# Attention readout: the low-part context product reduced to two half-height matmuls, with new row layouts for the split softmax weights and the context

A Trainium2 kernel in raw Bass, reviewed for correctness before it was run.

## The reference

~~~python
import numpy as np
import jax
import jax.numpy as jnp
def _softmax(x, axis=-1):
    return jax.nn.softmax(x, axis=axis)
def _gelu(x):
    return jax.nn.gelu(x, approximate=True)
def _silu(x):
    return jax.nn.silu(x)
def _sigmoid(x):
    return jax.nn.sigmoid(x)
def _layernorm(x, axis=-1, eps=1e-05):
    m = jnp.mean(x, axis=axis, keepdims=True)
    v = jnp.var(x, axis=axis, keepdims=True)
    return (x - m) / jnp.sqrt(v + eps)
def _scatter_add(tgt, idx, src, axis=0):
    return tgt.at[idx].add(src)
def _segment_sum(src, seg, n):
    return jax.ops.segment_sum(src, seg, n)
kernel_name = 'mk_xattn_ffn_d1_seqx_r2_228e2e'
def setup_inputs(seed: int=0):
    np.random.seed(seed)
    _w = jnp.asarray
    def _rec_inputs():
        import jax
        import jax.numpy as jnp
        _rk = jax.random.key(seed)
        x = -0.000125 + 0.9999 * jax.random.normal(jax.random.fold_in(_rk, 1), (8, 1024, 1024), jnp.float32)
        _lenS = 1024 - jax.random.randint(jax.random.fold_in(_rk, 7), (8,), 0, max(1, 1024 // 4) + 1, jnp.int32)
        _lenS2 = 64 - jax.random.randint(jax.random.fold_in(_rk, 8), (8,), 0, max(1, 64 // 4) + 1, jnp.int32)
        _ctx_2048P = jax.random.normal(jax.random.fold_in(_rk, 11), (8, 16, 1024), jnp.float32)
        _ctx_2048c = jax.random.dirichlet(jax.random.fold_in(_rk, 511), 0.3 * jnp.ones((16,), jnp.float32), (8, 64))
        _ctx_2048t = jnp.einsum('bsk,bkd->bsd', _ctx_2048c, _ctx_2048P)
        _ctx_2048t = _ctx_2048t * jax.lax.rsqrt(jnp.mean(jnp.square(_ctx_2048t)) + 1e-12) * 0.953939
        ctx_2048 = -0.000514642 + 1.00011 * (_ctx_2048t + 0.3 * jax.random.normal(jax.random.fold_in(_rk, 611), (8, 64, 1024), jnp.float32))
        _validS = jnp.arange(1024)[None, :] < _lenS[:, None]
        _validS2 = jnp.arange(64)[None, :] < _lenS2[:, None]
        _causal = jnp.tril(jnp.ones((1024, 1024), dtype=bool))
        mask_BxS2_bk0 = jnp.logical_not(jnp.broadcast_to(_validS2[:, :], (8, 64)))
        return (x, ctx_2048, mask_BxS2_bk0)
    x, ctx_2048, mask_BxS2_bk0 = _rec_inputs()
    def _L0_xattn_setup():
        import jax, jax.numpy as jnp
        import numpy as np
        key = jax.random.key(seed)
        k1, k2, k3 = jax.random.split(key, 3)
        B, S, D, M = (8, 1024, 1024, 128)
        hidden_states = jax.random.normal(k1, (B, S, D), dtype=jnp.float32)
        memory_tokens = jax.random.normal(k2, (B, M, D), dtype=jnp.float32)
        memory_mask = jax.random.randint(k3, (B, M), 0, 2).astype(jnp.bool_)
        return {'hidden_states': hidden_states, 'memory_tokens': memory_tokens, 'memory_mask': memory_mask}
    _L0_xattn_all = _L0_xattn_setup()
    _L0_xattn_in = {k: v for k, v in _L0_xattn_all.items() if k in ()}
    del _L0_xattn_all
    def _L0_ffn_setup():
        import jax, jax.numpy as jnp
        import numpy as np
        NUM_EXPERTS = 8
        RANK = 16
        TOP_K = 2
        SCALING = 32.0 / RANK
        IN_F = 1024
        OUT_F = 1024
        key = jax.random.key(seed)
        k1, k2, k3, k4, k5 = jax.random.split(key, 5)
        B, T = (4, 1024)
        x = jax.random.normal(k1, (B, T, IN_F), dtype=jnp.float32)
        bound_w = 1.0 / np.sqrt(IN_F)
        weight = jax.random.uniform(k2, (OUT_F, IN_F), jnp.float32, -bound_w, bound_w)
        lora_A = jax.random.uniform(k3, (NUM_EXPERTS, RANK, IN_F), jnp.float32, -bound_w, bound_w)
        lora_B = 0.02 * jax.random.normal(k4, (NUM_EXPERTS, OUT_F, RANK), dtype=jnp.float32)
        router_w = jax.random.uniform(k5, (NUM_EXPERTS, IN_F), jnp.float32, -bound_w, bound_w)
        return {'x': x, 'weight': weight, 'lora_A': lora_A, 'lora_B': lora_B, 'router_w': router_w}
    _L0_ffn_all = _L0_ffn_setup()
    _L0_ffn_in = {k: v for k, v in _L0_ffn_all.items() if k in ('weight', 'lora_A', 'lora_B', 'router_w')}
    del _L0_ffn_all
    return {'x': x, 'ctx_2048': ctx_2048, 'mask_BxS2_bk0': mask_BxS2_bk0, 'L0_ffn_weight': _L0_ffn_in['weight'], 'L0_ffn_lora_A': _L0_ffn_in['lora_A'], 'L0_ffn_lora_B': _L0_ffn_in['lora_B'], 'L0_ffn_router_w': _L0_ffn_in['router_w']}
def reference(x, ctx_2048, mask_BxS2_bk0, L0_ffn_weight, L0_ffn_lora_A, L0_ffn_lora_B, L0_ffn_router_w):
    import jax
    import jax.numpy as jnp
    def _L0_xattn_ref(hidden_states, memory_tokens, memory_mask):
        import jax, jax.numpy as jnp
        import numpy as np
        B, S, D = hidden_states.shape
        scale = 1.0 / jnp.sqrt(jnp.asarray(D, hidden_states.dtype))
        scores = jnp.einsum('bsd,bmd->bsm', hidden_states, memory_tokens) * scale
        neg_inf = jnp.asarray(-1e+30, scores.dtype)
        scores = jnp.where(memory_mask[:, None, :], scores, neg_inf)
        attn = jax.nn.softmax(scores, axis=-1)
        readout = jnp.einsum('bsm,bmd->bsd', attn, memory_tokens)
        valid_b = jnp.any(memory_mask, axis=-1)
        out = jnp.where(valid_b[:, None, None], readout, jnp.zeros_like(readout))
        return out
    def _L0_ffn_ref(x, weight, lora_A, lora_B, router_w):
        import jax, jax.numpy as jnp
        import numpy as np
        NUM_EXPERTS = 8
        RANK = 16
        TOP_K = 2
        SCALING = 32.0 / RANK
        IN_F = 1024
        OUT_F = 1024
        B, T, D = x.shape
        N = B * T
        base = jnp.einsum('btd,od->bto', x, weight)
        logits = jnp.einsum('btd,ed->bte', x, router_w)
        probs = jax.nn.softmax(logits, axis=-1)
        topk_vals, topk_idx = jax.lax.top_k(probs, TOP_K)
        topk_vals = topk_vals / topk_vals.sum(axis=-1, keepdims=True)
        w_dense = jnp.zeros((N, NUM_EXPERTS), dtype=x.dtype).at[jnp.arange(N)[:, None], topk_idx.reshape(N, TOP_K)].set(topk_vals.reshape(N, TOP_K))
        x_flat = x.reshape(N, D)
        Ax = jnp.einsum('nd,erd->ner', x_flat, lora_A)
        expert_out = jnp.einsum('ner,ne,eor->no', Ax, w_dense, lora_B) * SCALING
        return base + expert_out.reshape(B, T, OUT_F)
    x = x + _L0_xattn_ref(_layernorm(x, axis=-1), ctx_2048, mask_BxS2_bk0)
    x = x + _L0_ffn_ref(_layernorm(x, axis=-1), L0_ffn_weight, L0_ffn_lora_A, L0_ffn_lora_B, L0_ffn_router_w)
    return x
_drawn_inputs = setup_inputs
def setup_inputs(seed=0):
    import zlib
    import numpy as np
    out = dict(_drawn_inputs(seed))
    spreads = {}
    factors = {}
    for name, (base, spread) in spreads.items():
        noise = np.random.default_rng([zlib.crc32(name.encode()), seed]).standard_normal(out[name].shape)
        drawn = base * np.exp(spread * noise) if base else spread * noise
        out[name] = jnp.asarray(drawn.astype(out[name].dtype))
    for name, factor in factors.items():
        out[name] = (out[name] * factor).astype(out[name].dtype)
    return out
~~~

## The kernel before

This version passed the check below.

Parts that the change does not touch are left out, as marked.

~~~python
import concourse.bass as bass
from concourse import mybir
from contextlib import ExitStack
def xattn_lora_moe_kernel(
    nc: bass.Bass,
    x_in: bass.AP,
    xT_in: bass.AP,
    ctx_in: bass.AP,
    ctxT_in: bass.AP,
    wT_in: bass.AP,
    bT_in: bass.AP,
    out: bass.AP,
):
    f32 = mybir.dt.float32
    f32r = mybir.dt.float32r
    u8 = mybir.dt.uint8
    u32 = mybir.dt.uint32
    ALU = mybir.AluOpType
    ACT = mybir.ActivationFunctionType
    AX = mybir.AxisListType
    P = 128
    NT, _, D = x_in.shape
    NB, _, _, M = ctxT_in.shape
    ER, O = bT_in.shape
    WC = wT_in.shape[2]
    LR = WC - O
    E = LR - ER
    R = ER // E
    C = D // P
    HC = C // 2
    H = 512
    TPB = NT // NB
    CW = ctx_in.shape[2]
    T2 = 2 * P
    XS = 8
    XF = 4
    XA = 5
    Q = 4
    QP = P // Q
    DQ = D // Q
    EQ = E // Q
    TS = 2
    QS = Q // TS
    EPS = 1e-5
    SCALING = 2.0
    SCALE = float(D) ** -0.5
    MASKED = 1e30
    assert D == 2 * H and O == 2 * H and M * 2 == P and ER == P and TPB % XS == 0
    SIDE = WC // 48 * 16
    W0 = O - 2 * SIDE
    WP = -(-WC // 16) * 16
    GROUPS = [(2 * SIDE, W0 + LR), (0, SIDE), (SIDE, SIDE)]
    OUTS = [(0, W0), (W0, SIDE), (W0 + SIDE, SIDE)]
    G = len(GROUPS)
    WPARTS = 4
    CP = C // WPARTS
    LAST = (NB - 1, TPB - 1)
# ... lines 58 to 68 left out
    def pairs(tile, per, more=0):
        b, j = tile
        return b * (TPB // 2 * per) + (j // 2 * per + more)
    stack = ExitStack()
    with stack:
        def sb(name, shape, dt=f32):
            return stack.enter_context(nc.sbuf_tensor(name, shape, dt))
        def ps(name, shape):
            return stack.enter_context(nc.psum_tensor(name, shape, f32))
        def sem(name):
            return stack.enter_context(nc.semaphore(name))
# ... lines 80 to 84 left out
        b_raw = w_raw[1][:, 0:3, :].rearrange("p c n -> p (c n)")[:, 0:O]
        ctxT = sb("ctxT", [P, C, 2 * M], f32r)
        ctx_hi = sb("ctx_hi", [P, D], f32r)
        ctx_lo = sb("ctx_lo", [P, D], f32r)
        ctx_raw = sb("ctx_raw", [P, CW])
        mask_raw = ctx_raw[:, D:CW].bitcast(u8)
        ctxT_raw = sb("ctxT_raw", [P, C, M])
        ctx_sum = sb("ctx_sum", [P, M])
        mask_f = sb("mask_f", [P, M])
        mask_bias = sb("mask_bias", [P, M])
        x_first = sb("x_first", [P, XF, D])
        xn = sb("xn", [P, D])
        xq = sb("xq", [P, Q, DQ])
        xT_raw = sb("xT_raw", [P, 2, 2, C, P])
        xT_parts = sb("xT_parts", [P, 2, 2, C, P], f32r)
        xT_hi = xT_parts[:, 0]
        xT_lo = xT_parts[:, 1]
        sT = sb("sT", [P, T2])
        x2T = sb("x2T", [P, C, P])
        xT2_hi = sb("xT2_hi", [P, 2, C, P], f32r)
        xT2_lo = sb("xT2_lo", [P, 2, C, P], f32r)
        ident = sb("ident", [P, P])
        one_dth = sb("one_dth", [P, P])
        s_part = sb("s_part", [P, M])
        s_all = sb("s_all", [P, M])
        e_all = sb("e_all", [P, M])
        e_split = sb("e_split", [P, 2 * M], f32r)
        eT = sb("eT", [P, P], f32r)
        h = sb("h", [P, ER])
        hT_hi = sb("hT_hi", [P, P], f32r)
        hT_lo = sb("hT_lo", [P, P], f32r)
        any_valid = sb("any_valid", [P, 1])
        iota8 = sb("iota8", [P, E])
        neg_half = sb("neg_half", [P, 1])
        eps_sum = sb("eps_sum", [P, 1])
        neg_mean1 = sb("neg_mean1", [P, 1])
        sum_sq1 = sb("sum_sq1", [P, 1])
        var_eps1 = sb("var_eps1", [P, 1])
        rstd1 = sb("rstd1", [P, 1])
        first_stats1 = sb("first_stats1", [P, 12])
        first_mean_var1 = sb("first_mean_var1", [P, 2])
        stats2 = sb("stats2", [P, 12])
        mean_var2 = sb("mean_var2", [P, 2])
        var_eps2 = sb("var_eps2", [P, 1])
        rstd2 = sb("rstd2", [P, 1])
        neg_mean2 = sb("neg_mean2", [P, 1])
        shift2 = sb("shift2", [P, 1])
        neg_max = sb("neg_max", [P, 1])
        e_sum = sb("e_sum", [P, 1])
        e_inv = sb("e_inv", [P, 1])
        e_scale = sb("e_scale", [P, 1])
        top8 = sb("top8", [P, 8])
        top8_at = sb("top8_at", [P, 8], u32)
        top2_at = sb("top2_at", [P, 2])
        gate_num = sb("gate_num", [P, 1])
        gate_den = sb("gate_den", [P, 1])
        gate_inv = sb("gate_inv", [P, 1])
        gate_b = sb("gate_b", [P, E])
        w_dense = sb("w_dense", [P, E])
        x_rest = [w_raw[0], w_raw[1], w_raw[1], w_raw[1]]
        x_from = [0, 0, D, 2 * D]
        hq = w_raw[0][:, C - 1, 0:P]
        eq = w_raw[0][:, C - 1, P:2 * P]
        e_raw = w_raw[0][:, C - 1, 2 * P:3 * P]
        sq = w_raw[0][:, C - 2, 0:T2]
        s_raw = w_raw[0][:, C - 3, 0:T2].rearrange("p (i k c) -> p i k c", i=Q, k=2)
        base_ps = [[ps(f"base_ps{g}_{k}", [P, H]) for k in range(2 if g == 0 else 1)] for g in range(G)]
        s_ps = ps("s_ps", [P, H])
        h_ps = ps("h_ps", [P, H])
        ro_ps = ps("ro_ps", [P, D])
        st_ps = ro_ps[:, 0:2 * M]
        et_ps = ro_ps[:, H:H + P]
        def x(tile):
            i = slot(tile) - XF
            if i < 0:
                return x_first[:, slot(tile), :]
            return x_rest[i][:, :, :].rearrange("p c n -> p (c n)")[:, x_from[i]:x_from[i] + D]
        def base_bank(tile, g):
            return base_ps[g][tile[1] % len(base_ps[g])]
        def lr_ps(tile):
            return base_bank(tile, 0)[:, W0:W0 + LR]
        def first_x2T(tile, i):
            if tile == (0, 0):
                return base_bank(tile, 1 + i)[:, :]
            return base_bank(tile, 0)[:, :] if i == 0 else h_ps[:, :]
        def first_e(i):
            return e_split[:, :].rearrange("p (r j) -> p j r", j=Q)[:, 2 * i:2 * i + 2, :]
        def by_blocks(t):
            return t.rearrange("p (j r) -> p j r", r=QP)
        def half(t, i):
            return t[:, i * H:(i + 1) * H]
        def in_turn(t):
            return t.rearrange("p (k n) -> p n k", k=2)
        def chunks(t, i):
            return t[:, i * HC:(i + 1) * HC, :].rearrange("p c n -> p (c n)")
        def w_columns(t, g):
            c0, n = GROUPS[g]
            return t[:, :, c0:c0 + n]
        def w_part(t, g, r):
            return w_columns(t, g)[:, r * CP:(r + 1) * CP, :]
        def raw_part(g, r):
            return w_raw[g % 2][:, r * CP:(r + 1) * CP, 0:GROUPS[g][1]]
        x_loaded = [sem(f"x_loaded{s}") for s in range(XS)]
        stored = [sem(f"stored{s}") for s in range(XS)]
        xT_loaded = [[sem(f"xT_loaded{k}_{i}") for i in range(2)] for k in range(2)]
        ctxT_loaded = sem("ctxT_loaded")
        ctxT_rest_loaded = sem("ctxT_rest_loaded")
        xT_rest_loaded = [sem(f"xT_rest_loaded{i}") for i in range(2)]
        x_rest_loaded = [sem(f"x_rest_loaded{i}") for i in range(2)]
        ctx_loaded = sem("ctx_loaded")
        ctx_rest_loaded = sem("ctx_rest_loaded")
        first_ctx_half = sem("first_ctx_half")
        first_xT_half = sem("first_xT_half")
        w_loaded = [[sem(f"w_loaded{g}_{r}") for r in range(WPARTS)] for g in range(G)]
        b_loaded = sem("b_loaded")
        CONSTANTS = E + 4
# ... lines 201 to 205 left out
        w_split = [[sem(f"w_split{g}_{r}") for r in range(WPARTS)] for g in range(G)]
        b_hi_done = sem("b_hi_done")
        b_split = sem("b_split")
        ctx_sum_done = sem("ctx_sum_done")
        ctx_mean_done = sem("ctx_mean_done")
        ctx_centred = sem("ctx_centred")
        ctxT_hi_done = sem("ctxT_hi_done")
        ctxT_split = sem("ctxT_split")
        ctx_hi_done = sem("ctx_hi_done")
        ctx_split = sem("ctx_split")
        mask_step = sem("mask_step")
        ln1_step = sem("ln1_step")
        var_eps1_done = sem("var_eps1_done")
        rstd1_done = sem("rstd1_done")
        xT_hi_done = sem("xT_hi_done")
        xT_split = sem("xT_split")
        first_sT_done = sem("first_sT_done")
        first_sT_copied = sem("first_sT_copied")
        first_ln1_step = sem("first_ln1_step")
        first_xn_half = sem("first_xn_half")
        sT_done = sem("sT_done")
        sT_copied = sem("sT_copied")
        scores_done = sem("scores_done")
        softmax_step = sem("softmax_step")
        exp_done = sem("exp_done")
        e_split_done = sem("e_split_done")
        eT_done = sem("eT_done")
        eT_copied = sem("eT_copied")
        readout_done = sem("readout_done")
        x1_done = sem("x1_done")
        ln2_step = sem("ln2_step")
        rstd2_done = sem("rstd2_done")
        neg_mean2_done = sem("neg_mean2_done")
        shift2_done = sem("shift2_done")
        xn_done = sem("xn_done")
        xq_loaded = sem("xq_loaded")
        x2T_done = sem("x2T_done")
        x2T_hi_done = sem("x2T_hi_done")
        x2T_split = sem("x2T_split")
        lr_done = sem("lr_done")
        router_step = sem("router_step")
        gate_exp_done = sem("gate_exp_done")
        h_done = sem("h_done")
        h_half = sem("h_half")
        hT_done = sem("hT_done")
        hq_done = sem("hq_done")
        eq_done = sem("eq_done")
        e_loaded = sem("e_loaded")
        sq_done = sem("sq_done")
        s_loaded = sem("s_loaded")
        h_loaded = sem("h_loaded")
        hT_hi_done = sem("hT_hi_done")
        hT_split = sem("hT_split")
        base_done = sem("base_done")
        FREE = 2 * G
        out_done = sem("out_done")
        block = stack.enter_context(nc.Block())
        def w_low(engine, g, r):
            engine.wait_ge(w_hi_done[g], r + 1)
            engine.tensor_tensor(w_part(w_lo, g, r), raw_part(g, r), w_part(w_hi, g, r).bitcast(f32),
                                 ALU.subtract).then_inc(w_split[g][r], 1)
        def first_ctx_low(engine, i, done):
            engine.wait_ge(ctx_hi_done, 1)
            engine.tensor_tensor(half(ctx_lo, i), half(ctx_raw, i), half(ctx_hi, i).bitcast(f32),
                                 ALU.subtract).then_inc(done, 1)
        def ctx_low(engine, b):
            engine.wait_ge(ctx_hi_done, b + 1)
            engine.tensor_tensor(ctx_lo[:, :], ctx_raw[:, 0:D], ctx_hi[:, :].bitcast(f32),
                                 ALU.subtract).then_inc(ctx_split, 1)
        @block.sync
        def _(sp):
# ... lines 277 to 325 left out
            def e_exchange(tile):
                sp.wait_ge(eq_done, count(tile, 1, 1 - 5))
                for i in range(Q):
                    sp.dma_start(e_raw[:, i * QP:(i + 1) * QP], eq[i * QP:(i + 1) * QP, :]).then_inc(e_loaded, 16)
            def s_exchange(tile):
                sp.wait_ge(sq_done, pairs(tile, 1, 1 - 3))
                for i in range(Q):
                    sp.dma_start(s_raw[:, i].rearrange("p k c -> p (k c)"),
                                 sq[i * QP:(i + 1) * QP, :]).then_inc(s_loaded, 16)
            def step(tile, first=False):
                b, j = tile
                if exists(after(tile, 2)) and not first:
# ... lines 338 to 431 left out
        def _(act):
            def ctxT_high(b):
                act.wait_ge(ctx_centred, b + 1)
                act.copy(ctxT[:, :, 0:M], ctxT_raw[:, :, :]).then_inc(ctxT_hi_done, 1)
            def ctx_high(b):
                act.wait_ge(ctx_loaded, b * 16 + 16)
                if isinstance(b, int) and b == 0:
                    act.wait_ge(ctx_rest_loaded, 16)
                act.wait_ge(readout_done, count((b, 0), 2))
                act.copy(ctx_hi[:, :], ctx_raw[:, 0:D]).then_inc(ctx_hi_done, 1)
            def norm1_mean(tile):
                b, j = tile
# ... lines 444 to 449 left out
                if not isinstance(b, int) or b > 0 or j > 1:
                    act.wait_ge(x2T_split, count(tile, 2, -4))
                act.activation(junk, xs, ACT.Identity, scale=-1.0 / D, accum_out=neg_mean1[:, :]).then_inc(ln1_step, 1)
            def norm1_squares(tile):
                xs = x(tile)
                junk = x2T[:, :, :].rearrange("p c n -> p (c n)")
                act.wait_ge(ln1_step, count(tile, 2, 1))
                act.activation(junk, xs, ACT.Square, bias=neg_mean1[:, :], accum_out=sum_sq1[:, :]).then_inc(ln1_step, 1)
            def xT_high(tile, i):
                b, j = tile
                k = j // 2 % 2
                act.wait_ge(xT_loaded[k][i], b * (16 * TPB // 4) + 16 * (j // 4 + 1))
                if isinstance(b, int) and tile == (0, 0):
                    act.wait_ge(xT_rest_loaded[i], 16)
                act.wait_ge(sT_done, pairs(tile, 1))
                act.copy(xT_hi[:, i], xT_raw[:, k, i]).then_inc(xT_hi_done, 1)
            def sT_copy(tile):
                act.wait_ge(sT_done, pairs(tile, 1, 1))
                act.wait_ge(scores_done, count(tile, 1))
                act.copy(sT[:, :], s_ps[:, 0:T2]).then_inc(sT_copied, 1)
            def softmax_exp(tile):
                act.wait_ge(softmax_step, count(tile, 5, 3))
                if turned_on_pe(tile, 6):
                    act.wait_ge(eT_done, count(tile, 1))
                else:
                    act.wait_ge(eq_done, count(tile, 1, -5))
                act.activation(e_all[:, :], s_all[:, :], ACT.Exp, bias=neg_max[:, :],
                               accum_out=e_sum[:, :]).then_inc(exp_done, 1)
                act.activation(e_split[:, 0:M], s_all[:, :], ACT.Exp, bias=neg_max[:, :]).then_inc(exp_done, 1)
            def eT_copy(tile):
                act.wait_ge(e_loaded, count(tile, 16 * Q, 16 * Q * (1 - 5)))
                act.wait_ge(readout_done, count(tile, 2))
                act.copy(eT[:, :], e_raw).then_inc(eT_copied, 1)
            def first_softmax_exp(tile):
                act.wait_ge(softmax_step, count(tile, 5, 3))
                act.wait_ge(e_split_done, count(tile, 1))
                act.wait_ge(x1_done, count(tile, 2))
                act.wait_ge(eT_done, count(tile, 1))
                act.activation(e_all[:, :], s_all[:, :], ACT.Exp, bias=neg_max[:, :],
                               accum_out=e_sum[:, :]).then_inc(exp_done, 1)
                act.activation(first_e(0), by_blocks(s_all[:, :]), ACT.Exp, bias=neg_max[:, :]).then_inc(exp_done, 1)
            def first_eT_copy(tile):
                act.wait_ge(eT_done, count(tile, 1, 1))
                act.wait_ge(readout_done, count(tile, 2))
                act.copy(eT[:, :], et_ps).then_inc(eT_copied, 1)
            def norm2(tile):
                act.wait_ge(shift2_done, count(tile, 1, 1))
                act.wait_ge(x2T_done, count(tile, TS))
                act.activation(xn[:, :], x(tile), ACT.Identity, bias=shift2[:, :],
                               scale=rstd2[:, :]).then_inc(xn_done, 1)
            def x2T_high(tile):
                act.wait_ge(x2T_done, count(tile, TS, TS))
                for i in range(2):
                    act.copy(chunks(xT2_hi[:, tile[1] % 2], i), chunks(x2T, i)).then_inc(x2T_hi_done, 1)
            def gate_exp(tile):
                act.wait_ge(router_step, count(tile, 7, 1))
                act.activation(gate_num[:, :], top8[:, 0:1], ACT.Exp, bias=top8[:, 1:2],
                               scale=-1.0).then_inc(gate_exp_done, 1)
            def hT_high(tile):
                act.wait_ge(h_loaded, count(tile, 16 * Q, 16 * Q * (1 - 2)))
                act.wait_ge(base_done, count(tile, G))
                act.copy(hT_hi[:, :], h[:, :]).then_inc(hT_hi_done, 1)
            def first_hT_high(tile):
                act.wait_ge(hT_done, count(tile, 1, 1))
                act.copy(hT_hi[:, :], h_ps[:, 0:P]).then_inc(hT_hi_done, 1)
            def first_sT_copy():
                act.wait_ge(first_sT_done, 1)
                act.copy(sT[:, 0:P], s_ps[:, 0:P]).then_inc(first_sT_copied, 1)
            def second_sT_copy():
                act.wait_ge(sT_done, 1)
                act.copy(sT[:, P:T2], s_ps[:, P:T2]).then_inc(sT_copied, 1)
            def first_norm2(tile):
                act.wait_ge(shift2_done, count(tile, 1, 1))
                act.wait_ge(x2T_done, count(tile, TS))
                for i, done in enumerate([first_xn_half, xn_done]):
                    act.activation(half(xn, i).rearrange("p (c a n) -> p a c n", a=Q, n=QP),
                                   x(tile).rearrange("p (a c n) -> p a c n", a=Q, n=QP)[:, :, i * HC:(i + 1) * HC],
                                   ACT.Identity, bias=shift2[:, :], scale=rstd2[:, :]).then_inc(done, 1)
            def first_x2T_high(tile):
                for i in range(2):
                    act.wait_ge(x2T_done, count(tile, TS, i + 1))
                    act.copy(chunks(xT2_hi[:, tile[1] % 2], i), first_x2T(tile, i)).then_inc(x2T_hi_done, 1)
            def b_high():
                act.wait_ge(b_loaded, 16)
                act.copy(b_hi[:, :], b_raw).then_inc(b_hi_done, 1)
            def w_high(g, r):
                act.wait_ge(w_loaded[g][r], 16)
                act.copy(w_part(w_hi, g, r), raw_part(g, r)).then_inc(w_hi_done[g], 1)
            def step(tile):
                b, j = tile
# ... lines 540 to 570 left out
            act.wait_ge(constants_ready, CONSTANTS)
            act.copy(gate_num[:, :], neg_half[:, :]).then_inc(tables_loaded, 1)
            xT_high((0, 0), 0)
            ctxT_high(0)
# ... lines 575 to 633 left out
        def _(dve):
# ... lines 635 to 644 left out
            def ctx_sum_chunks(b):
                dve.wait_ge(ctxT_loaded, b * 16 + 16)
                if b == 0:
                    dve.wait_ge(ctxT_rest_loaded, 16)
                dve.tensor_reduce(out=ctx_sum[:, :], in_=ctxT_raw[:, :, :].rearrange("p c m -> p m c"), axis=AX.X,
                                  op=ALU.add).then_inc(ctx_sum_done, 1)
            def ctx_centre(b):
# ... lines 652 to 659 left out
            def first_norm1_stats():
                for i, loaded in enumerate([x_loaded[1], x_rest_loaded[1]]):
                    dve.wait_ge(loaded, 16)
                    dve.bn_stats(first_stats1[:, 6 * i:6 * i + 6], half(x((0, 1)), i)).then_inc(first_ln1_step, 1)
                dve.wait_ge(first_ln1_step, 2)
                dve.sem_inc(waits_alone, 1)
# ... lines 666 to 689 left out
            def softmax_scores(tile):
# ... lines 691 to 693 left out
                    dve.wait_ge(mask_step, b * 3 + (j // TPB * 3 + 3))
                dve.wait_ge(rstd1_done, count(tile, 1, 1))
                dve.wait_ge(s_loaded, pairs(tile, 16 * Q, 16 * Q * (1 - 3)))
                dve.scalar_tensor_tensor(out=by_blocks(s_part[:, :]), in0=s_raw[:, 2:4, k, :], scalar=rstd1[:, :],
                                         in1=by_blocks(mask_bias[:, :]), op0=ALU.mult, op1=ALU.add)\
                   .then_inc(softmax_step, 1)
                dve.wait_ge(softmax_step, count(tile, 5, 1))
                dve.scalar_tensor_tensor(out=by_blocks(s_all[:, :]), in0=s_raw[:, 0:2, k, :], scalar=rstd1[:, :],
                                         in1=by_blocks(s_part[:, :]), op0=ALU.mult, op1=ALU.add)\
                   .then_inc(softmax_step, 1)
                dve.wait_ge(softmax_step, count(tile, 5, 2))
                dve.tensor_reduce(out=neg_max[:, :], in_=s_all[:, :], axis=AX.X, op=ALU.max,
                                  negate=True).then_inc(softmax_step, 1)
            def first_softmax_scores(tile):
                if tile == (0, 0):
                    dve.wait_ge(mask_step, 3)
                dve.wait_ge(rstd1_done, count(tile, 1, 1))
                dve.wait_ge(scores_done, count(tile, 1, 1))
                dve.scalar_tensor_tensor(out=s_part[:, :], in0=st_ps[:, M:2 * M], scalar=rstd1[:, :],
                                         in1=mask_bias[:, :], op0=ALU.mult, op1=ALU.add).then_inc(softmax_step, 1)
                dve.wait_ge(softmax_step, count(tile, 5, 1))
                dve.scalar_tensor_tensor(out=s_all[:, :], in0=st_ps[:, 0:M], scalar=rstd1[:, :],
                                         in1=s_part[:, :], op0=ALU.mult, op1=ALU.add).then_inc(softmax_step, 1)
                dve.wait_ge(softmax_step, count(tile, 5, 2))
                dve.tensor_reduce(out=neg_max[:, :], in_=s_all[:, :], axis=AX.X, op=ALU.max,
                                  negate=True).then_inc(softmax_step, 1)
            def softmax_split(tile):
                dve.wait_ge(exp_done, count(tile, 2, 2))
                dve.tensor_tensor(e_split[:, M:2 * M], e_all[:, :], e_split[:, 0:M].bitcast(f32),
                                  ALU.subtract).then_inc(e_split_done, 1)
                softmax_sum(tile)
            def e_transposes(tile):
                dve.wait_ge(e_split_done, count(tile, 1, 1))
                dve.transpose(eq, e_split[:, :].bitcast(f32)).then_inc(eq_done, 1)
            def s_transposes(tile):
                dve.wait_ge(sT_done, pairs(tile, 1, 1))
                dve.transpose(sq.rearrange("p (j k c) -> p k j c", k=2, c=QP),
                              s_ps[:, 0:T2].rearrange("p (j c k) -> p k j c", k=2, c=QP)).then_inc(sq_done, 1)
            def first_softmax_split(tile):
                dve.wait_ge(exp_done, count(tile, 2, 2))
                dve.tensor_tensor(first_e(1), by_blocks(e_all[:, :]), first_e(0).bitcast(f32),
                                  ALU.subtract).then_inc(e_split_done, 1)
                softmax_sum(tile)
            def softmax_sum(tile):
                dve.reciprocal(e_inv[:, :], e_sum[:, :]).then_inc(softmax_step, 1)
                dve.wait_ge(softmax_step, count(tile, 5, 4))
                dve.tensor_tensor(e_scale[:, :], e_inv[:, :], any_valid[:, :], ALU.mult).then_inc(softmax_step, 1)
            def add_readout(tile):
                dve.wait_ge(softmax_step, count(tile, 5, 5))
                for i in range(2):
                    xh = half(x(tile), i)
                    dve.wait_ge(readout_done, count(tile, 2, i + 1))
                    dve.scalar_tensor_tensor(out=xh, in0=half(ro_ps, i), scalar=e_scale[:, :], in1=xh,
                                             op0=ALU.mult, op1=ALU.add).then_inc(x1_done, 1)
            def norm2_stats(tile):
                dve.wait_ge(x1_done, count(tile, 2, 2))
                for i in range(2):
                    dve.bn_stats(stats2[:, 6 * i:6 * i + 6], half(x(tile), i)).then_inc(ln2_step, 1)
            def norm2_moments(tile):
                dve.wait_ge(ln2_step, count(tile, 4, 2))
                dve.sem_inc(waits_alone, 1)
                dve.bn_aggr(mean_var2[:, :], stats2[:, :]).then_inc(ln2_step, 1)
                dve.wait_ge(ln2_step, count(tile, 4, 3))
                dve.tensor_scalar(var_eps2[:, :], mean_var2[:, 1:2], EPS, None, ALU.add).then_inc(ln2_step, 1)
                dve.tensor_scalar(neg_mean2[:, :], mean_var2[:, 0:1], -1.0, None, ALU.mult).then_inc(neg_mean2_done, 1)
            def x2_transposes(tile, i):
                dve.wait_ge(xq_loaded, count(tile, 16 * Q, -16 * Q * 2))
                if exists(after(tile, 2)):
                    dve.wait_ge(ln1_step, count(after(tile, 2), 2, 2))
# ... lines 763 to 771 left out
            def router_top(tile):
# ... lines 773 to 780 left out
                dve.tensor_copy(top2_at[:, :], top8_at[:, 0:2]).then_inc(router_step, 1)
            def router_gate(tile, turned=False):
                dve.wait_ge(gate_exp_done, count(tile, 1, 1))
                dve.tensor_scalar(gate_den[:, :], gate_num[:, :], 1.0, 1.0 / SCALING, ALU.add, ALU.mult)\
# ... lines 785 to 897 left out
            for i in range(2):
                xT_low((0, 2), i)
            router_gate((0, 0), turned=True)
            first_x2T_low((0, 1))
            w_low(dve, 2, 1)
# ... lines 903 to 914 left out
            router_top((0, 1))
            router_gate((0, 1), turned=True)
            first_softmax_scores((0, 3))
            xT_low((0, 4), 0)
# ... lines 919 to 932 left out
        def _(pe):
            def three(out_, a_hi, a_lo, w_h, w_l, start, stop, again=False):
                pe.matmul(out_, a_hi, w_h, start=start, stop=False, skip_group_check=again)
                pe.matmul(out_, a_hi, w_l, start=False, stop=False, skip_group_check=again)
                return pe.matmul(out_, a_lo, w_h, start=False, stop=stop, skip_group_check=again)
            def ctx_mean(b):
                pe.wait_ge(ctx_sum_done, b + 1)
                pe.matmul(h_ps[:, P:P + M], one_dth[:, :], ctx_sum[:, :], start=True, stop=True).then_inc(ctx_mean_done, 1)
            def first_scores(i):
                pe.wait_ge(first_xT_half, i + 1)
                cols = s_ps[:, i * P:(i + 1) * P]
                for c in range(C):
                    if c == HC:
                        pe.wait_ge(xT_split, i + 1)
                    pe.matmul(cols, ctxT[:, c, :], xT_hi[:, i, c, :], start=(c == 0), stop=False)
                    mm = pe.matmul(cols, ctxT[:, c, :], xT_lo[:, i, c, :], start=False, stop=(c == C - 1))
                mm.then_inc(first_sT_done if i == 0 else sT_done, 1)
            def pair_scores(tile):
# ... lines 951 to 954 left out
                for c in range(C):
                    pe.matmul(s_ps[:, 0:T2], ctxT[:, c, :], xT_hi[:, :, c, :].rearrange("p t n -> p n t"),
                              start=(c == 0), stop=False)
                    mm = pe.matmul(s_ps[:, 0:T2], ctxT[:, c, :], xT_lo[:, :, c, :].rearrange("p t n -> p n t"),
                                   start=False, stop=(c == C - 1))
                mm.then_inc(sT_done, 1)
            def first_pair_scores(tile):
                pe.wait_ge(xT_split, pairs(tile, 2, 2))
                for c in range(C):
                    pe.matmul(s_ps[:, 0:T2], ctxT[:, c, :], xT_hi[:, :, c, :], start=(c == 0), stop=False)
                    mm = pe.matmul(s_ps[:, 0:T2], ctxT[:, c, :], xT_lo[:, :, c, :], start=False, stop=(c == C - 1))
                mm.then_inc(sT_done, 1)
            def first_x2_transposes(tile):
                for i, done in enumerate([first_xn_half, xn_done]):
                    pe.wait_ge(done, count(tile, 1, 1))
                    for c in range(HC):
                        k = (i * HC + c) * P
                        mm = pe.transpose(first_x2T(tile, i)[:, c * P:(c + 1) * P], xn[:, k:k + P], ident[:, :])
                    mm.then_inc(x2T_done, 1)
            def warm(n):
                for _ in range(n):
                    pe.matmul(base_bank((0, 1), 0)[:, 0:P], one_dth[:, :], one_dth[:, :], start=True, stop=True)
            def scores(tile):
                k = tile[1] % 2
                pe.wait_ge(sT_copied, pairs(tile, 1, 1))
                pe.wait_ge(x1_done, count(tile, 2))
                pe.transpose(st_ps, sT[:, k * P:(k + 1) * P], ident[:, :]).then_inc(scores_done, 1)
            def e_transpose(tile):
                pe.wait_ge(e_split_done, count(tile, 1, 1))
                pe.transpose(et_ps, e_split[:, :].bitcast(f32), ident[:, :]).then_inc(eT_done, 1)
            def readout(tile):
                b, j = tile
                first = isinstance(b, int) and tile == (0, 0)
                if j % TPB == 0 and not first:
                    pe.wait_ge(ctx_split, b + j // TPB + 1)
                pe.wait_ge(eT_copied, count(tile, 1, 1))
                for i in range(2):
                    if first:
                        pe.wait_ge(first_ctx_half if i == 0 else ctx_split, 1)
                    pe.matmul(half(ro_ps, i), eT[:, :], in_turn(half(ctx_hi, i)), start=True, stop=False)
                    pe.matmul(half(ro_ps, i), eT[:, :], in_turn(half(ctx_lo, i)), start=False, stop=True)\
                      .then_inc(readout_done, 1)
            def base(tile, g, chunks_):
                k = tile[1] % 2
                ps_ = base_bank(tile, g)[:, 0:GROUPS[g][1]]
                if chunks_[0] == 0:
                    pe.wait_ge(out_done, count(tile, G, FREE - len(base_ps[g]) * G + g + 1))
                for c in chunks_:
                    if g == 0 and c % HC == 0:
                        pe.wait_ge(x2T_split, count(tile, 2, c // HC + 1))
                    mm = three(ps_, xT2_hi[:, k, c, :], xT2_lo[:, k, c, :], in_turn(w_columns(w_hi, g)[:, c, :]),
                               in_turn(w_columns(w_lo, g)[:, c, :]), c == 0, g == 0 and c == C - 1)
                if g == 0 and c == C - 1:
                    mm.then_inc(lr_done, 1)
            def first_base(g, product, chunks_):
                ps_ = base_bank((0, 0), g)[:, 0:GROUPS[g][1]]
                for c in chunks_:
                    if product == 0 and c % CP == 0:
                        pe.wait_ge(w_hi_done[g], c // CP + 1)
                    if product == 2 and c % CP == 0:
                        pe.wait_ge(w_split[g][c // CP], 1)
                    if g == 0 and c % HC == 0 and product == 0:
                        pe.wait_ge(x2T_hi_done, c // HC + 1)
                    if g == 0 and c % HC == 0 and product == 1:
                        pe.wait_ge(x2T_split, c // HC + 1)
                    a = xT2_lo if product == 1 else xT2_hi
                    w = w_lo if product == 2 else w_hi
                    mm = pe.matmul(ps_, a[:, 0, c, :], in_turn(w_columns(w, g)[:, c, :]), start=(product == 0 and c == 0),
                                   stop=(g == 0 and product == 2 and c == C - 1))
                if g == 0 and product == 2 and c == C - 1:
# ... lines 1025 to 1029 left out
            def lora_second(tile, g):
# ... lines 1031 to 1033 left out
                pe.wait_ge(hT_split, count(tile, 1, 1))
                three(base_bank(tile, g)[:, 0:n], hT_hi[:, :], hT_lo[:, :], in_turn(b_hi[:, o0:o0 + n]),
                      in_turn(b_lo[:, o0:o0 + n]), False, True, again=(g == 0)).then_inc(base_done, 1)
            def step(tile):
                b, j = tile
# ... lines 1039 to 1129 left out
def kernel(x, ctx_2048, mask_BxS2_bk0, L0_ffn_weight, L0_ffn_lora_A, L0_ffn_lora_B, L0_ffn_router_w):
    import numpy as np
    import concourse.bacc as bacc
    from concourse import mybir as mb
    from concourse.bass_utils import run_bass_kernel_spmd
    P = 128
    def by_contraction(a):
        n, d = a.shape
        return np.ascontiguousarray(a.T.reshape(d // P, P, n).transpose(1, 0, 2))
    def by_blocks(a):
        n, d = a.shape
        return np.ascontiguousarray(a.reshape(4, n // 4, d).transpose(1, 0, 2).reshape(n, d))
    def by_fourths(a):
        n, d = a.shape
        return np.ascontiguousarray(a.reshape(n // 4, 4, d).transpose(1, 0, 2).reshape(n, d))
    def by_quadrants(a):
        n, d = a.shape
        return np.ascontiguousarray(a.T.reshape(4, d // P, P // 4, n).transpose(0, 2, 1, 3).reshape(P, d // P, n))
    def in_turn(a, widths):
        out, at = [], 0
        for n in widths:
            out += [a[at:at + n:2], a[at + 1:at + n:2]]
            at += n
        return np.concatenate(out)
    x, ctx, mask = np.asarray(x), np.asarray(ctx_2048), np.asarray(mask_BxS2_bk0)
    weight, lora_a, lora_b, router = (
        np.asarray(a) for a in (L0_ffn_weight, L0_ffn_lora_A, L0_ffn_lora_B, L0_ffn_router_w))
    B, S, D = x.shape
    E, R, _ = lora_a.shape
    O = weight.shape[0]
    side = (O + E * R + E) // 48 * 16
    w0 = O - 2 * side
    ctx_cols = [in_turn(rows.T, [D // 2, D // 2]).T for rows in ctx]
    mask_words = np.ascontiguousarray(mask).view(np.float32)[:, None, :].repeat(P, axis=1)
    arrays = {
        "x": np.ascontiguousarray(x.reshape(B * S // P, P, D)),
        "xT": np.stack([by_contraction(rows if i < 6 else by_fourths(rows))
                        for i, rows in enumerate(x.reshape(B * S // P, P, D))]),
        "ctx": np.concatenate([np.stack([by_blocks(np.concatenate([rows, rows])) for rows in ctx_cols]), mask_words], axis=2),
        "ctxT": np.stack([by_contraction(rows) for rows in ctx]),
        "wT": by_quadrants(in_turn(np.concatenate([weight[w0:], weight[:w0], lora_a.reshape(E * R, D), router]),
                                   [side, side, w0 + E * R + E])),
        "bT": by_blocks(in_turn(lora_b.transpose(1, 0, 2).reshape(O, E * R), [w0, side, side]).T),
    }
    nc = bacc.Bacc("TRN2", target_bir_lowering=False, num_devices=1)
    args = [nc.dram_tensor(f"in_{n}", a.shape, mb.dt.from_np(a.dtype), kind="ExternalInput").ap()
            for n, a in arrays.items()]
    out = nc.dram_tensor("out", (B * S // P, P, O), mb.dt.float32, kind="ExternalOutput").ap()
    xattn_lora_moe_kernel(nc, *args, out)
    r = run_bass_kernel_spmd(nc, [{f"in_{n}": a for n, a in arrays.items()}], core_ids=[0])
    return r.results[0]["out"].reshape(B, S, O)
~~~

## The change

The readout multiplies the stacked high and low softmax weights by both `ctx_hi` and `ctx_lo`, so it also pays for the negligible low × low product. The change keeps all 128 rows for `ctx_hi` but uses only the 64 high rows for `ctx_lo`. One output half runs in the upper rows of the PE array and the other in the lower rows, so the two matmuls can overlap. To support this, the split weights and the context are relaid with high rows in partitions 0–63 and low rows in 64–127, and a second copy of the high rows, `eT_up`, is placed in partitions 64–127.

~~~diff
--- before.py
+++ after.py
@@ -109,8 +109,9 @@
         s_all = sb("s_all", [P, M])
         e_all = sb("e_all", [P, M])
         e_split = sb("e_split", [P, 2 * M], f32r)
         eT = sb("eT", [P, P], f32r)
+        eT_up = sb("eT_up", [P, P], f32r)
         h = sb("h", [P, ER])
         hT_hi = sb("hT_hi", [P, P], f32r)
         hT_lo = sb("hT_lo", [P, P], f32r)
         any_valid = sb("any_valid", [P, 1])
@@ -167,9 +168,13 @@
             if tile == (0, 0):
                 return base_bank(tile, 1 + i)[:, :]
             return base_bank(tile, 0)[:, :] if i == 0 else h_ps[:, :]
         def first_e(i):
-            return e_split[:, :].rearrange("p (r j) -> p j r", j=Q)[:, 2 * i:2 * i + 2, :]
+            return e_split[:, i * M:(i + 1) * M].rearrange("p (r j) -> p j r", j=Q)
+        def e_part(i):
+            return e_split[:, :].rearrange("p (j i r) -> p i j r", j=Q, i=2)[:, i]
+        def by_fours(t):
+            return t.rearrange("p (j r) -> p j r", j=Q)
         def by_blocks(t):
             return t.rearrange("p (j r) -> p j r", r=QP)
         def half(t, i):
             return t[:, i * H:(i + 1) * H]
@@ -230,8 +235,9 @@
         exp_done = sem("exp_done")
         e_split_done = sem("e_split_done")
         eT_done = sem("eT_done")
         eT_copied = sem("eT_copied")
+        eT_raised = sem("eT_raised")
         readout_done = sem("readout_done")
         x1_done = sem("x1_done")
         ln2_step = sem("ln2_step")
         rstd2_done = sem("rstd2_done")
@@ -474,25 +480,27 @@
                 else:
                     act.wait_ge(eq_done, count(tile, 1, -5))
                 act.activation(e_all[:, :], s_all[:, :], ACT.Exp, bias=neg_max[:, :],
                                accum_out=e_sum[:, :]).then_inc(exp_done, 1)
-                act.activation(e_split[:, 0:M], s_all[:, :], ACT.Exp, bias=neg_max[:, :]).then_inc(exp_done, 1)
+                act.activation(e_part(0), by_fours(s_all[:, :]), ACT.Exp, bias=neg_max[:, :]).then_inc(exp_done, 1)
             def eT_copy(tile):
                 act.wait_ge(e_loaded, count(tile, 16 * Q, 16 * Q * (1 - 5)))
                 act.wait_ge(readout_done, count(tile, 2))
                 act.copy(eT[:, :], e_raw).then_inc(eT_copied, 1)
+                act.copy(eT_up[M:P, :], e_raw[0:M, :]).then_inc(eT_raised, 1)
             def first_softmax_exp(tile):
                 act.wait_ge(softmax_step, count(tile, 5, 3))
                 act.wait_ge(e_split_done, count(tile, 1))
                 act.wait_ge(x1_done, count(tile, 2))
                 act.wait_ge(eT_done, count(tile, 1))
                 act.activation(e_all[:, :], s_all[:, :], ACT.Exp, bias=neg_max[:, :],
                                accum_out=e_sum[:, :]).then_inc(exp_done, 1)
-                act.activation(first_e(0), by_blocks(s_all[:, :]), ACT.Exp, bias=neg_max[:, :]).then_inc(exp_done, 1)
+                act.activation(first_e(0), by_fours(s_all[:, :]), ACT.Exp, bias=neg_max[:, :]).then_inc(exp_done, 1)
             def first_eT_copy(tile):
                 act.wait_ge(eT_done, count(tile, 1, 1))
                 act.wait_ge(readout_done, count(tile, 2))
                 act.copy(eT[:, :], et_ps).then_inc(eT_copied, 1)
+                act.copy(eT_up[M:P, :], et_ps[0:M, :]).then_inc(eT_raised, 1)
             def norm2(tile):
                 act.wait_ge(shift2_done, count(tile, 1, 1))
                 act.wait_ge(x2T_done, count(tile, TS))
                 act.activation(xn[:, :], x(tile), ACT.Identity, bias=shift2[:, :],
@@ -718,9 +726,9 @@
                 dve.tensor_reduce(out=neg_max[:, :], in_=s_all[:, :], axis=AX.X, op=ALU.max,
                                   negate=True).then_inc(softmax_step, 1)
             def softmax_split(tile):
                 dve.wait_ge(exp_done, count(tile, 2, 2))
-                dve.tensor_tensor(e_split[:, M:2 * M], e_all[:, :], e_split[:, 0:M].bitcast(f32),
+                dve.tensor_tensor(e_part(1), by_fours(e_all[:, :]), e_part(0).bitcast(f32),
                                   ALU.subtract).then_inc(e_split_done, 1)
                 softmax_sum(tile)
             def e_transposes(tile):
                 dve.wait_ge(e_split_done, count(tile, 1, 1))
@@ -730,9 +738,9 @@
                 dve.transpose(sq.rearrange("p (j k c) -> p k j c", k=2, c=QP),
                               s_ps[:, 0:T2].rearrange("p (j c k) -> p k j c", k=2, c=QP)).then_inc(sq_done, 1)
             def first_softmax_split(tile):
                 dve.wait_ge(exp_done, count(tile, 2, 2))
-                dve.tensor_tensor(first_e(1), by_blocks(e_all[:, :]), first_e(0).bitcast(f32),
+                dve.tensor_tensor(first_e(1), by_fours(e_all[:, :]), first_e(0).bitcast(f32),
                                   ALU.subtract).then_inc(e_split_done, 1)
                 softmax_sum(tile)
             def softmax_sum(tile):
                 dve.reciprocal(e_inv[:, :], e_sum[:, :]).then_inc(softmax_step, 1)
@@ -991,9 +999,11 @@
                 for i in range(2):
                     if first:
                         pe.wait_ge(first_ctx_half if i == 0 else ctx_split, 1)
                     pe.matmul(half(ro_ps, i), eT[:, :], in_turn(half(ctx_hi, i)), start=True, stop=False)
-                    pe.matmul(half(ro_ps, i), eT[:, :], in_turn(half(ctx_lo, i)), start=False, stop=True)\
+                pe.wait_ge(eT_raised, count(tile, 1, 1))
+                for i, e_hiT in enumerate([eT[0:M, :], eT_up[M:P, :]]):
+                    pe.matmul(half(ro_ps, i), e_hiT, in_turn(half(ctx_lo, i)[i * M:(i + 1) * M, :]), start=False, stop=True)\
                       .then_inc(readout_done, 1)
             def base(tile, g, chunks_):
                 k = tile[1] % 2
                 ps_ = base_bank(tile, g)[:, 0:GROUPS[g][1]]
@@ -1164,9 +1174,9 @@
     arrays = {
         "x": np.ascontiguousarray(x.reshape(B * S // P, P, D)),
         "xT": np.stack([by_contraction(rows if i < 6 else by_fourths(rows))
                         for i, rows in enumerate(x.reshape(B * S // P, P, D))]),
-        "ctx": np.concatenate([np.stack([by_blocks(np.concatenate([rows, rows])) for rows in ctx_cols]), mask_words], axis=2),
+        "ctx": np.concatenate([np.stack([np.concatenate([by_blocks(rows), by_blocks(rows)]) for rows in ctx_cols]), mask_words], axis=2),
         "ctxT": np.stack([by_contraction(rows) for rows in ctx]),
         "wT": by_quadrants(in_turn(np.concatenate([weight[w0:], weight[:w0], lora_a.reshape(E * R, D), router]),
                                    [side, side, w0 + E * R + E])),
         "bT": by_blocks(in_turn(lora_b.transpose(1, 0, 2).reshape(O, E * R), [w0, side, side]).T),
~~~

## The check

The check is the build for the chip, then a run in the instruction-level simulator with its race detector on. The run must end, and the outputs must be finite and agree with the reference within bounds. The ways it can end:

A. it passes
B. a data race: two accesses to the same memory (SBUF, PSUM or DRAM) that nothing orders, a PSUM bank conflict among them
C. a semaphore race: a wait that different increments can meet, or an increment or clear that is not ordered with a wait and can change what the wait sees
D. deadlock or hang: instructions wait on each other for ever, whether the build finds the cycle, the simulator stops, or the run times out
E. NaN or inf turns up in an output or on the way
F. wrong values: finite, but they differ from the reference by more than the check allows
G. a read of memory that was never written or still holds another tile's data, or an access out of bounds
H. the build refuses the kernel: no space, an operand or instruction that the hardware rules do not allow, or a check of the builder such as low-precision accumulation
I. the chip stops the program with an error

## The review, before the run

**Layout, exchanged tiles: safe.** `e_part(i)` puts m = 16j+r in column 32j+16i+r. The block transpose and the four DMAs send column 32j+a to partition 4a+j. With a = 16i+r that is partition 64i+4r+j. The host's `np.concatenate([by_blocks(rows), by_blocks(rows)])` puts row 16j+r at 64i+4r+j, so the two agree.

**Layout, PE-turned tiles: safe.** `first_e(i)` writes column 64i+4r+j, from `by_fours(s_all)` for i = 0 and from `by_fours(e_all)` for i = 1. The PE transpose turns that column into the same partition. High weights sit in 0–63 and low weights in 64–127 on both paths.

**Operands of the low product: safe.**
- `eT[0:M]` meets `ctx_lo[0:M]`, and `eT_up[M:P]` meets `ctx_lo[M:P]`; both are high weights against matching rows.
- `eT_up[0:M]` is never written and never read.
- Every f32r operand is written as f32r.
- Start partitions 0 and 64 with K=64 are legal row tiles, and the two outputs lie in different banks.

**Numerics: safe.** Only low × low is dropped, which `three` already omits elsewhere.

**Counts: safe.** `readout_done` still rises by 2 per tile, with half 0 complete at the first increment. `eT_raised` rises once per tile on both copy paths, and `count(tile, 1, 1)` matches that.

**Reuse of `eT`, `eT_up` and `e_raw`: safe.** Both copies follow `act.wait_ge(readout_done, count(tile, 2))`, which covers the last matmul that reads `eT_up`. On the exchanged path the second copy reads `e_raw`. The low matmuls wait on `eT_raised` before they raise `readout_done`, so any later reuse ordered behind the readout is also behind that copy.

**Space: tight.** The visible tensors, plus estimates for the hidden weight buffers, come to about 206 KiB per partition before `eT_up`. The new tensor adds 512 bytes, so it should still fit in roughly 208 KiB.

**Least trusted place: `et_ps` in the early tiles.** For tiles transposed on PE, `et_ps = ro_ps[:, H:H + P]`. The transposed weights therefore lie in the first 128 columns of the bank that holds readout half 1.

ACT now reads that region twice:
- `act.copy(eT[:, :], et_ps).then_inc(eT_copied, 1)`
- `act.copy(eT_up[M:P, :], et_ps[0:M, :]).then_inc(eT_raised, 1)`

PE waits on `eT_copied`, then issues both `ctx_hi` matmuls. Only after them comes `pe.wait_ge(eT_raised, count(tile, 1, 1))`. The second of those matmuls writes `half(ro_ps, 1)` with `start=True`, which is columns H to 2H on all 128 partitions. That overwrites the bytes ACT's second copy reads.

`eT_copied` marks only the end of the first copy, so nothing orders the second read before this write. In the old code the single copy finished before `eT_copied`, so the alias was safe.

The offset −5 in `eT_copy`'s `e_loaded` wait and in the `eq_done` waits suggests tiles 0 to 4 take `first_eT_copy`. Tile (0,0) has an extra `ctx_split` wait before half 1, which might hide the problem there. Tiles (0,1) to (0,4) have no such wait.

By time the two are also close. PE needs only the 512-column half-0 matmul, about 213 ns warm, before writing half 1. ACT's PSUM read takes about (172+128)/1.2 = 250 ns. Values might survive a run by luck, but the accesses stay unordered. The Trainium skill's PSUM page also treats a TensorE write and a ScalarE read on one bank and quadrant at the same time as a collision.

The fix is to wait for `eT_raised` before the half-1 `ctx_hi` matmul, or to read `eT_up`'s rows from somewhere outside the readout bank.

Chances: A 8%, B 81%, C 2%, D 1%, E 0.5%, F 3%, G 1%, H 3%, I 0.5%.

Forecast: B

## The result

The version failed with a data race.

~~~text
PsumBankConflict: PSUM bank conflict (core 0): PE WRITE(ro_ps) and the earlier Activation READ(ro_ps) both use PSUM bank 7, partitions 0-31, and nothing orders them: the earlier instruction is Activation instruction #19 and engine PE is only synchronized with Activation instructions through #18. Two engines may not access one 2048-byte PSUM bank within the same 32-partition quadrant at the same time, reads included and whether or not their bytes overlap (here partitions 0-63 on Activation and 0-127 on PE): the bank is one single-ported RAM per partition and the hardware does not arbitrate. On trn2 the NEFF runs to completion and NRT reports TRAINIUM_NC_ERROR_TYPE_PSUM_COLLISION (NRT_EXEC_COMPLETED_WITH_ERR, code 1004), a colliding read can return corrupted data and a colliding Activation or DVE write is mostly dropped; measured for every pairing of a PE write, an Activation read or write and a DVE read or write in one block, clean across quadrants and across banks. Order the two with a semaphore wait, or put them on different banks. (neuron-cc's scheduler fences such pairs, in a pass concourse does not run; Tile serializes the accesses to each PSUM bank.)
Prior Instruction I-1080 : ACT TensorCopy out=[dt.float32r@eT_up_set+8192:[[128, 64], [1, 128]]] in=[dt.float32@ro_ps_set+512:[[1024, 64], [1, 128]]]  update:S[eT_raised]++1
Current Instruction I-6466 :  PE Matmult wait:S[ctx_split]>=1 out=[dt.float32@ro_ps_set+512:[[1024, 128], [1, 512]]] in=[dt.float32r@ctx_hi_set+512:[[1024, 128], [1, 256], [256, 2]], dt.float32r@eT_set:[[128, 128], [1, 128]]] start_tensor_calc=True stop_tensor_calc=False tile_size=(128, 128) tile_position=(0, 0) 
~~~

## The repair

A later version passed the same check. Against the failing version:

~~~diff
--- before.py
+++ after.py
@@ -993,18 +993,20 @@
             def readout(tile):
                 b, j = tile
                 first = isinstance(b, int) and tile == (0, 0)
                 if j % TPB == 0 and not first:
                     pe.wait_ge(ctx_split, b + j // TPB + 1)
                 pe.wait_ge(eT_copied, count(tile, 1, 1))
                 for i in range(2):
                     if first:
                         pe.wait_ge(first_ctx_half if i == 0 else ctx_split, 1)
+                    if i == 1 and turned_on_pe(tile, 5):
+                        pe.wait_ge(eT_raised, count(tile, 1, 1))
                     pe.matmul(half(ro_ps, i), eT[:, :], in_turn(half(ctx_hi, i)), start=True, stop=False)
                 pe.wait_ge(eT_raised, count(tile, 1, 1))
                 for i, e_hiT in enumerate([eT[0:M, :], eT_up[M:P, :]]):
                     pe.matmul(half(ro_ps, i), e_hiT, in_turn(half(ctx_lo, i)[i * M:(i + 1) * M, :]), start=False, stop=True)\
                       .then_inc(readout_done, 1)
             def base(tile, g, chunks_):
                 k = tile[1] % 2
                 ps_ = base_bank(tile, g)[:, 0:GROUPS[g][1]]
                 if chunks_[0] == 0:
~~~

## Why

The added copy in `first_eT_copy` makes ACT read `et_ps` twice:

- `act.copy(eT[:, :], et_ps).then_inc(eT_copied, 1)`
- `act.copy(eT_up[M:P, :], et_ps[0:M, :]).then_inc(eT_raised, 1)`

`et_ps` has no storage of its own. It is `ro_ps[:, H:H + P]`, the first 128 columns of readout half 1. Each half is 512 float32 values, or 2048 bytes, so half 1 fills one PSUM bank. The tool calls it bank 7.

In `readout`, PE waits on `eT_copied` and then issues both `ctx_hi` matmuls. The one for `i = 1` writes `half(ro_ps, 1)` with `start=True`. The changed code placed `pe.wait_ge(eT_raised, count(tile, 1, 1))` after that loop. That position protects the reads of `eT_up` by the low product, but it comes too late for the source of the copy that fills `eT_up`.

Before the change, the single copy's increment released the bank, so `eT_copied` was enough. After it, `eT_copied` says nothing about the second read.

The message matches operand by operand. The ACT instruction writes `eT_up`, reads `ro_ps_set+512` on 64 partitions, and updates `eT_raised`. The PE instruction writes `ro_ps_set+512` on 128 partitions and 512 columns, from `ctx_hi_set+512`, with start true and stop false. PE is ordered behind ACT only through #18, and the read is #19. This fits the two adjacent copies, the first of which carries `eT_copied`.

The PE instruction also identifies the tile. Its wait is `ctx_split` >= 1. In `readout` that constant comes only from the `first` branch with `i = 1`; the other `ctx_split` wait is for `b + j // TPB + 1` on tiles other than the first, which is at least 2. So the report concerns tile (0, 0).

The `ctx_split` wait does not help there. The helpers shown that make the low context part wait on `ctx_hi_done`, which comes from ACT's copy of the context. Nothing shown in that chain follows the `eT_up` copy, and the tool's count through #18 agrees.

The bytes overlap as well: partitions 0–63, columns 512–639 of `ro_ps`. Beyond the bank conflict this is an unordered read before an overwrite.

The repair adds two lines in front of the matmul:

- `if i == 1 and turned_on_pe(tile, 5):`
- `pe.wait_ge(eT_raised, count(tile, 1, 1))`

On the tiles the condition selects, PE can now start half 1 only after the second copy has completed. This orders the accesses themselves, so it cures the fault and does not merely quiet the check. Half 0 lies in the other bank and still starts early.

The condition appears to leave out the exchanged tiles. There `eT_copy` takes both copies from `e_raw` in SBUF, so no PSUM bank is shared.

The later unconditional `eT_raised` wait stays. It orders the `eT_up` write before the low matmul on the exchanged tiles and is redundant on the tiles that already waited.

The new layouts (`e_part`, `by_fours`, the host context order) and the half-height matmuls are unchanged by the repair and have no part in the fault.

Some points are not settled. The tool names one pair. The code gives other tiles that use `first_eT_copy` the same exposure, but no report for them is shown. The definition of `turned_on_pe` and the call sites of `first_eT_copy` are left out; that the argument 5 covers those tiles rests on the passing run. What values the failing version would have produced was not run.

## On a chip

Yes, it can do harm: the Trainium skill's PSUM page says a TensorE write and a ScalarE read on one bank and quadrant at the same time are not arbitrated, raise `PSUM_COLLISION` and mostly give the reader wrong data. Even without a same-cycle collision, the code lets the matmul overwrite the softmax weights before ACT copies them into `eT_up`. How often the two would meet on a chip is not shown.

## The review in hindsight

The review forecast the right letter and named the exact pair. The deciding step was to resolve the alias `et_ps = ro_ps[:, H:H + P]` and then ask what `eT_copied` still certifies once a second reader follows it: "`eT_copied` marks only the end of the first copy, so nothing orders the second read before this write." Its first proposed fix, waiting for `eT_raised` before the half-1 `ctx_hi` matmul, is what the repair does on the tiles selected by `turned_on_pe(tile, 5)`.

One hedge was wrong. It said "Tile (0,0) has an extra `ctx_split` wait before half 1, which might hide the problem there." The tool reported precisely the matmul that carries that wait. The visible helpers show that the low context part waits on `ctx_hi_done`, raised by ACT's context copy, and nothing there waits for the `eT_up` copy. A semaphore that may happen to arrive late is no ordering, and the review could have said so of tile (0, 0) too.

## What to carry to other kernels

When a change adds a second reader of a buffer, find every instruction that later overwrites the buffer, follow aliases into PSUM banks, and check that its wait covers the new reader and not only the old one. A wait placed to protect the copy's destination may come too late to protect its source; the two may be needed at different points in the consumer's stream. In PSUM the test between two engines is bank by 32-partition quadrant, and a wait on a semaphore whose increment does not follow the access does not order that access, even when the wait sits on the conflicting instruction.
